# A change to a kernel

A Trainium2 kernel in raw Bass. Each change is traced through the code before it is run; then its result is given, and at the end why.

## The inputs

From the reference program:

~~~python
kernel_name = 'mk_prb_d1_jaxref_r8_bf320b'
_drawn_inputs = setup_inputs
def setup_inputs(seed: int=0):
    np.random.seed(seed)
    _w = jnp.asarray
    def _L0_attn_setup():
        import jax, jax.numpy as jnp
        import numpy as np
        B, S, D, H = (2, 256, 256, 16)
        HD = D // H
        NEG = jnp.float32(-1000000000.0)
        key = jax.random.key(seed)
        ks = jax.random.split(key, 6)
        slopes = np.array([2 ** (-8.0 * (i + 1) / H) for i in range(H)], dtype=np.float32)
        return {'hidden_states': jax.random.normal(ks[0], (B, S, D), jnp.float32), 'qkv_w': jax.random.normal(ks[1], (3 * D, D), jnp.float32) * (1.0 / np.sqrt(D)), 'qkv_b': jax.random.normal(ks[2], (3 * D,), jnp.float32) * 0.01, 'out_w': jax.random.normal(ks[3], (D, D), jnp.float32) * (1.0 / np.sqrt(D)), 'out_b': jax.random.normal(ks[4], (D,), jnp.float32) * 0.01, 'alibi_slopes': jnp.asarray(slopes)}
    _L0_attn_in = _L0_attn_setup()
    def _L0_ffn_setup():
        import jax, jax.numpy as jnp
        import numpy as np
        B, S, H = (1, 128, 256)
        F = 128
        E = 16
        K = 2
        NS = 1
        ROUTE_SCALE = 1.0
        key = jax.random.key(seed)
        ks = jax.random.split(key, 8)
        def w(k, shape, fan_in):
            return jax.random.normal(k, shape, jnp.float32) * fan_in ** (-0.5)
        return {'hidden_states': jax.random.normal(ks[0], (B, S, H), jnp.float32), 'gate_w': w(ks[1], (H, E), H), 'expert_bias': jnp.zeros((E,), jnp.float32), 'shared_gate_w': w(ks[2], (H, F * NS), H), 'shared_up_w': w(ks[3], (H, F * NS), H), 'shared_down_w': w(ks[4], (F * NS, H), F * NS), 'experts_gate_up': w(ks[5], (E, H, 2 * F), H), 'experts_down': w(ks[6], (E, F, H), F)}
    _L0_ffn_in = _L0_ffn_setup()
    _d = {'L0_attn_hidden_states': _L0_attn_in['hidden_states'], 'L0_attn_qkv_w': _L0_attn_in['qkv_w'], 'L0_attn_qkv_b': _L0_attn_in['qkv_b'], 'L0_attn_out_w': _L0_attn_in['out_w'], 'L0_attn_out_b': _L0_attn_in['out_b'], 'L0_attn_alibi_slopes': _L0_attn_in['alibi_slopes'], 'L0_ffn_gate_w': _L0_ffn_in['gate_w'], 'L0_ffn_expert_bias': _L0_ffn_in['expert_bias'], 'L0_ffn_shared_gate_w': _L0_ffn_in['shared_gate_w'], 'L0_ffn_shared_up_w': _L0_ffn_in['shared_up_w'], 'L0_ffn_shared_down_w': _L0_ffn_in['shared_down_w'], 'L0_ffn_experts_gate_up': _L0_ffn_in['experts_gate_up'], 'L0_ffn_experts_down': _L0_ffn_in['experts_down']}
    _x0 = _d['L0_attn_hidden_states']
    _d['L0_attn_hidden_states'] = jax.random.normal(jax.random.fold_in(jax.random.key(seed), 1), (2, 1024, 256), dtype=_x0.dtype)
    del _x0
    return _d
def setup_inputs(seed=0):
    import zlib
    import numpy as np
    out = dict(_drawn_inputs(seed))
    spreads = {'L0_ffn_expert_bias': (0.0, 0.1)}
    factors = {'L0_attn_qkv_b': 5.958, 'L0_attn_out_b': 7.617}
    for name, (base, spread) in spreads.items():
        noise = np.random.default_rng([zlib.crc32(name.encode()), seed]).standard_normal(out[name].shape)
        drawn = base * np.exp(spread * noise) if base else spread * noise
        out[name] = jnp.asarray(drawn.astype(out[name].dtype))
    for name, factor in factors.items():
        out[name] = (out[name] * factor).astype(out[name].dtype)
    return out
~~~

## The kernel

This version passes the check below. Parts that the changes do not touch are left out, as marked.

~~~python
from contextlib import ExitStack
import numpy as np
import concourse.bass as bass
import concourse.mybir as mybir
F32 = mybir.dt.float32
F32R = mybir.dt.float32r
BF16 = mybir.dt.bfloat16
I32 = mybir.dt.int32
ALU = mybir.AluOpType
ACT = mybir.ActivationFunctionType
AX = mybir.AxisListType
P = 128
B, S, D, H = 2, 1024, 256, 16
HD = D // H
T = B * S
TT = T // P
KC = D // P
E, F, K_TOP = 16, 128, 2
NT = (K_TOP * T + E * (P - 1)) // P + 1
NT = -(-NT // 4) * 4
SLOTS = NT * P
HG = 4
NG = B * H // HG
QT = S // P
CH = 512
NEG = -1.0e30
LN_EPS = 1e-5
Q_PARTS = (0, 0, 0, 1, 1, 2)
K_PARTS = (0, 1, 2, 0, 1, 0)
AUX0 = 6 * HD
N_ALIBI = 12
N0 = AUX0 + N_ALIBI
K_MAX = N0
K_EXP = N0 + 3
N_AUX = K_EXP - AUX0
AUXP = H // 2 * N_AUX
STEPS = [(qc, kb) for qc in range(2) for kb in range(4 * qc + 4)]
NS = len(STEPS)
def max_pieces():
    out = [(0, 0, 4), (1, 0, 2), (1, 2, 2)]
    for qt in range(2, QT):
        out += [(qt, j, 1) for j in range(HG)]
    return out
PIECES = max_pieces()
NP = len(PIECES) + 1
RING = 4
EARLY = 7
def schedule():
    items = [("exp", s, j) for s in range(NS) for j in range(HG)]
    exp_cost = [CH - max(0, STEPS[s][1] * P - STEPS[s][0] * CH) + 230 for _, s, _ in items]
    pieces = []
    for (ahead, ps), (start, end) in WINDOWS:
        cost = [(1 + PIECES[p][0]) * P * PIECES[p][2] + 200 if p < NP - 1 else 100 for p in ps]
        pieces += [(start + (end - start) * sum(cost[:n]) / sum(cost), ahead, p) for n, p in enumerate(ps)]
    pieces.sort()
    out, now = [], 0
    for item, cost in zip(items, exp_cost):
        out.append(item)
        if item[2] == OUT_AFTER:
            out.append(("out", item[1]))
        now += cost / sum(exp_cost)
        while pieces and pieces[0][0] <= now:
            out.append(("max", *pieces.pop(0)[1:]))
    return out + [("max", *x[1:]) for x in pieces]
FIRST_HALF = 11
WINDOWS = [((1, range(EARLY, FIRST_HALF)), (0.0, 0.17)), ((1, range(FIRST_HALF, NP)), (0.17, 0.84)),
           ((2, range(EARLY)), (0.85, 1.0))]
OUT_AFTER = 2
ORDER = schedule()
FINAL = ([("divide", n) for n in range(2 * NG - 2)] + [("project", t) for t in range(QT)]
         + [("divide", n) for n in range(2 * NG - 2, 2 * NG)] + [("project", t) for t in range(QT, B * QT)])
BESIDE = 2 * NG - 2 + QT
def constants():
    bf = mybir.dt.np(BF16)
    k = np.arange(P)
    above = np.where(k[None, :] > k[:, None], NEG, 0.0)
    pos = np.arange(S)
    a, b, one = pos // 8 * 8, pos % 8, np.ones(S)
    tq = np.stack([one, a, one, b] * 3 + [one] * 3)
    tk = np.stack([a, one, b, one] * 3 + [one] * 3)
    coef = np.zeros((N_AUX, 2, 4), np.float32)
    for r in range(N_ALIBI):
        if r % 2 == 0:
            coef[r, 0, r // 4] = 1
            coef[r, 1, 3] = 1
        else:
            coef[r, 0, 3] = 1
            coef[r, 1, r // 4] = -1
    coef[N_ALIBI:, 1, 3] = 1
    e = np.arange(E)
    row = np.concatenate([E - e, (e[None, :] < e[:, None]).ravel(), np.tile(P * e, E), np.repeat(np.arange(NT), E)])
    sel = np.zeros((P, P), np.float32)
    for m in range(P):
        sel[m // 32 * 32 + HD, m] = 1
    perm = np.zeros((P, P), np.float32)
    perm[k, k // (P // 2) * (P // 2) + k % HD * HG + k // HD % HG] = 1
    lower = (k[:, None] < k[None, :]).astype(np.float32)
    return {
        "c_ident": np.eye(P, dtype=np.float32),
        "c_perm": perm,
        "c_bf": np.concatenate([np.eye(P), above, above.T, lower, np.ones((P, P))], 1).astype(bf),
        "c_pos": np.tile(np.concatenate([tq, tk], 1), (H // 2, 1)).astype(bf),
        "c_coef": np.tile(coef.reshape(N_AUX, 8), (H // 2, 1)),
        "c_sel": sel,
        "c_row": row.astype(np.float32),
    }
def build(nc, x, qkv_w, qkv_b, out_w, out_b, slopes, gate_w, ebias, sg_w, su_w, sd_w, e_gu, e_dn,
          c_ident, c_perm, c_bf, c_pos, c_coef, c_sel, c_row, y):
    ctx = ExitStack()
    with ctx:
        def sb(name, shape, dt=F32):
            return ctx.enter_context(nc.sbuf_tensor(name, shape, dt))
        def sem(name):
            return ctx.enter_context(nc.semaphore(name))
        x_sb = sb("x_sb", [P, TT, D])
        wo_t = sb("wo_t", [P, H // HG, D])
        ident = sb("ident", [P, P])
        cbf = sb("cbf", [P, 5 * P], BF16)
        sel = sb("sel", [P, P])
        v_sb = sb("v_sb", [P, NG, QT, HG * HD])
        yg = sb("yg", [P, 4, D])
        mx = sb("mx", [P, 2, HG * QT])
        nr = sb("nr", [HG * QT, 2, 3, P], BF16)
        nrf = sb("nrf", [HG * QT, 2, P])
        slot_i = sb("slot_i", [P, K_TOP, TT], I32)
        eid = sb("eid", [P, NT], I32)
        gates = sb("gates", [P, K_TOP, TT])
        mv_pad = sb("mv_pad", [P, 12])
        vg = sb("vg", [P, 2, QT, HG, 32])
        ps = ctx.enter_context(nc.psum_tensor("ps", [P, 8 * CH], F32))
        with nc.sbuf_tensor("xh", [P, KC, T], F32R) as xh, nc.sbuf_tensor("xl", [P, KC, T], F32R) as xl:
            pass
        qs = sb("qs", [P, 2, HG, S], BF16)
        ks = sb("ks", [P, 2, HG, S], BF16)
        with ExitStack() as early:
            def tmp(name, shape, dt=F32):
                return early.enter_context(nc.sbuf_tensor(name, shape, dt))
            xn = tmp("xn", [P, TT, D])
            with ExitStack() as first:
                parts = first.enter_context(nc.sbuf_tensor("parts", [P, RING, 3, CH], BF16))
                part_r = first.enter_context(nc.sbuf_tensor("part_r", [P, RING, CH], F32))
# ... lines 142 to 180 left out
            with ExitStack() as first:
                te_h = first.enter_context(nc.sbuf_tensor("te_h", [P, 2, F], F32))
                hh = first.enter_context(nc.sbuf_tensor("hh", [P, 2, F], F32))
            with nc.sbuf_tensor("logits_t", [E, T], F32) as logits_t:
                pass
            th = tmp("th", [P, 2, CH])
            hsh = tmp("hsh", [P, 2, CH])
            with ExitStack() as first:
                def now(name, shape, dt=F32):
                    return first.enter_context(nc.sbuf_tensor(name, shape, dt))
                w_nat = now("w_nat", [P, 6, D])
                wo_nat = now("wo_nat", [P, KC, H // HG, HG, 32])
                pos_t = now("pos_t", [AUXP, 2 * S], BF16)
                aux = now("aux", [AUXP, 4, S], BF16)
            w_dn = tmp("w_dn", [P, E, D])
            x_in = tmp("x_in", [P, 4, D])
            xt = tmp("xt", [P, 2, KC, P])
        pt = sb("pt", [P, 2, HG, CH])
        inv = sb("inv", [P, 2, CH])
        ot = sb("ot", [P, NG, S])
        def bank(n, w=CH, m=P):
            return ps[0:m, n * CH:n * CH + w]
        idb = cbf[:, 0:P]
        mask_q = cbf[:, P:2 * P]
        mask_k = cbf[:, 2 * P:3 * P]
        qkd = nc.dram_tensor("qk_parts", [2, 3, NG, HD, HG, S], BF16, kind="Internal").ap()
        auxd = nc.dram_tensor("aux_rows", [2, NG, HG, N_AUX, S], BF16, kind="Internal").ap()
        xsd = nc.dram_tensor("sorted_tokens", [SLOTS, D], F32, kind="Internal").ap()
        ysd = nc.dram_tensor("sorted_outputs", [SLOTS, D], F32, kind="Internal").ap()
        s_x = [sem(f"x_loaded{i}") for i in range(4)]
        s_w = sem("w_loaded")
        s_c = sem("consts_loaded")
        s_wo = sem("wo_loaded")
        s_ws = sem("small_weights_loaded")
        s_wgu = sem("expert_gate_up_loaded")
        s_wdn = sem("expert_down_loaded")
        s_zero = sem("zeroed")
# ... lines 218 to 256 left out
        s_dn = sem("tile_out_ready")
        s_yo = sem("tile_out_evacuated")
        s_ys = [sem(f"tile_out_stored{i}") for i in range(4)]
        s_ga = [sem(f"rows_gathered{i}") for i in range(4)]
        s_gw = sem("rows_weighed")
        s_gad = sem("rows_added")
        s_ld = [[[sem(f"{side}_half{half}_loaded{p}") for p in range(2)] for half in range(2)] for side in "qk"]
        s_first = [[[sem(f"first_{side}_half{half}_loaded{p}") for p in range(2)] for half in range(2)] for side in "qk"]
        s_vg = sem("vg_ready")
        s_mxr = sem("max_scores_ready")
        s_mxf = sem("max_slot_freed")
        s_nstep = sem("neg_step")
        s_n = sem("neg_ready")
        s_nl = [sem(f"neg_loaded{p}") for p in range(2)]
        s_st = sem("scores_ready")
        s_exp = sem("exp_done")
        s_pv = sem("pv_done")
        s_ev = sem("out_evacuated")
        s_fin = sem("final_step_ready")
        s_inv = sem("final_bank_freed")
        s_dv = sem("divided")
        s_y = sem("y_stored")
        block = ctx.enter_context(nc.Block())
        JOBS = ([("w", kc, c) for kc in range(KC) for c in range(3)] + [("o", oc, 0) for oc in range(2)]
                + [("b", 0, 0)] + [("x", n, 0) for n in range(TT // 2)]
                + [("g", n, 0) for n in range(T // CH)] + [("r", 0, 0)]
                + [("qk", fc, tc) for tc in range(2) for fc in range(4)] + [("k", 0, 0)]
                + [("qk", fc, tc) for tc in range(2, 4) for fc in range(4)] + [("v", n, 0) for n in range(TT // 2)])
        at = {kind: next(n for n, j in enumerate(JOBS) if j[0] == kind) for kind in ("x", "g")}
        X0, G0 = at["x"], at["g"]
        QKJ = [n for n, j in enumerate(JOBS) if j[0] == "qk"]
        NJ, NQK = len(JOBS), len(QKJ)
        HI_OF = [sum(j[0] in ("w", "x", "qk") for j in JOBS[:n + 1]) for n in range(NJ)]
        OUT_BANK = 3
        EXP_CREDIT, PV_CREDIT, MX_CREDIT = 3, 2, 2
        DMA = 16
        N_CONST = 10
        LOADS = 4
        SC = HD ** -0.5
        def load(queue, side, g, par, half, loaded):
            dst, order, done = (qs, ks)[side], (Q_PARTS, K_PARTS)[side], loaded[side][half][par]
            cols = slice(half * CH, (half + 1) * CH)
            for t0, n in ((0, 3), (3, 2), (5, 1)):
                p0 = order[t0]
                if side == 0:
                    src = qkd[0, p0:p0 + 1, bass.ds(g, 1), :, :, cols].rearrange("n g d j s -> (g n) d j s")
                    src = src.broadcast_to([n, HD, HG, CH])
                else:
                    src = qkd[1, 0:n, bass.ds(g, 1), :, :, cols].rearrange("n g d j s -> (g n) d j s")
                queue.dma_start(dst[HD * t0:HD * (t0 + n), par, :, cols], src).then_inc(done, DMA)
            rows = (N_ALIBI, N_AUX)[side]
            queue.dma_start(dst[AUX0:AUX0 + rows, par, :, cols],
                         auxd[side, bass.ds(g, 1), :, 0:rows, cols].rearrange("g j r s -> r (g j) s")
                         ).then_inc(done, DMA)
        @block.sync
        def _(sp):
# ... lines 313 to 333 left out
            for i in range(NQK):
                _, fc, tc = JOBS[QKJ[i]]
                side, g0 = fc // 2, tc // 2 * 4 + fc % 2 * 2
                cols = slice(tc % 2 * CH, (tc % 2 + 1) * CH)
                sp.wait_ge(s_res, i + 1)
                sp.dma_start(qkd[side, :, g0:g0 + 2, :, :, cols].rearrange("n g d j s -> (g d j) n s"),
                             parts[:, i % RING, :, :]).then_inc(s_parts[i % RING], DMA)
            for stored in s_parts:
# ... lines 342 to 344 left out
            def load_tile(k, u):
                sp.dma_start(x_in[:, u, :], xsd[bass.ds(k * P, P), :]).then_inc(s_xin[u], DMA)
            def store_tile(k, u):
                sp.wait_ge(s_yo, k + 1)
                sp.dma_start(ysd[bass.ds(k * P, P), :], y_out[:, u, :]).then_inc(s_ys[u], DMA)
            for k in range(4):
                load_tile(k, k)
            def store_neg(g, par):
                sp.wait_ge(s_n, g + 1)
                for r in range(3):
                    sp.dma_start(qs[N0 + r:N0 + r + 1, par, :, :].rearrange("o j (t c) -> o (j t) c", c=P),
                                 nr[:, par, r, :]).then_inc(s_nl[par], DMA)
            def next_tile(k, u):
                sp.wait_ge(s_tx, k - 3)
                load_tile(k, u)
# ... lines 360 to 367 left out
                store_tile(k, k % 4)
            store_neg(0, 0)
            def group(g, par, ahead):
                if ahead >= 2:
                    sp.wait_ge(s_st, g * (HG * NS) + HG * 4)
                    load(sp, 0, g + 2, par, 0, s_ld)
                    sp.wait_ge(s_st, g * (HG * NS) + HG * 8)
                    load(sp, 1, g + 2, par, 0, s_ld)
                if ahead >= 1:
                    store_neg(g + 1, 1 - par)
                if ahead >= 2:
                    sp.wait_ge(s_st, g * (HG * NS) + HG * NS)
                    load(sp, 0, g + 2, par, 1, s_ld)
                    load(sp, 1, g + 2, par, 1, s_ld)
            with sp.Fori(0, NG // 2 - 1) as i:
                group(i * 2, 0, 2)
                group(i * 2 + 1, 1, 2)
            group(NG - 2, 0, 1)
            yv = y.rearrange("b (t p) d -> p (b t) d", p=P)
            for t in range(TT):
                sp.wait_ge(s_inv, FINAL.index(("project", t)) + 1)
                sp.dma_start(yv[:, t, :], x_sb[:, t, :]).then_inc(s_y, DMA)
            sp.wait_ge(s_y, DMA * TT)
        @block.gpsimd
        def _(pool):
            g_ = nc.gpsimd
            step = [0]
            def link(ins):
                ins.then_inc(s_pool, 1)
                step[0] += 1
                pool.wait_ge(s_pool, step[0])
            g_.memset(y_out[:, :, :], 0.0).then_inc(s_zero, 1)
            g_.memset(wo_nat[:, :, :, :, :], 0.0).then_inc(s_zero, 1)
            g_.memset(eps_t[:, :], LN_EPS).then_inc(s_zero, 1)
            g_.memset(mv_pad[:, 0:1], 0.0).then_inc(s_pv, PV_CREDIT)
            g_.memset(mv_pad[:, 1:2], 0.0).then_inc(s_ev, 1)
            for n in range(8):
                g_.memset(mv_pad[:, 3 + n:4 + n], 0.0).then_inc(s_ld[n // 4][n // 2 % 2][n % 2], LOADS * DMA)
            link(g_.memset(vg[:, :, :, :, :], 0.0))
            link(g_.memset(vg[:, :, :, :, HD:HD + 1], 1.0))
            pool.wait_ge(s_c, DMA * N_CONST)
            g_.tensor_copy(qkb_row[:, :].rearrange("p (g d j) -> p g j d", j=HG, d=HD),
                           qkb_in[:, :].rearrange("p (g j d) -> p g j d", j=HG, d=HD)).then_inc(s_bias, 1)
            link(g_.tensor_copy(sl[:, 0, :], slope_in[:, :]))
            link(g_.tensor_tensor(slr[:, 1, :], slope_in[:, :], sl[:, 0, :], ALU.subtract))
# ... lines 413 to 415 left out
            for side in range(2):
                c = coef_t[:, 4 * side:4 * side + 4]
                link(g_.tensor_scalar(cq[:, side, :], sl[:, 0, :], c[:, 0:1], c[:, 3:4], ALU.mult, ALU.add))
                for k in (1, 2):
                    link(g_.tensor_scalar(slr[:, 0, :], sl[:, k, :], c[:, k:k + 1], None, ALU.mult))
                    link(g_.tensor_tensor(cq[:, side, :], cq[:, side, :], slr[:, 0, :], ALU.add))
            pool.wait_ge(s_slot, 1)
            pool.wait_ge(s_clear, NT // 4 * DMA)
            for t in range(TT):
                for k in range(K_TOP):
                    g_.indirect_dma_start(out=xsd, out_offset=bass.IndirectOffsetOnAxis(ap=slot_i[:, k, t:t + 1], axis=0),
                                          in_=xn[:, t, :], in_offset=None).then_inc(s_scat, DMA)
            def copy_v(g, par):
                g_.tensor_copy(vg[:, par, :, :, 0:HD],
                               v_sb[:, bass.ds(g, 1), :, :].rearrange("p g t (j d) -> p (g t) j d", d=HD)
                               ).then_inc(s_vg, 1)
            pool.wait_ge(s_free, NJ)
            copy_v(0, 0)
            copy_v(1, 1)
            pool.wait_ge(s_sh, TT // 2)
            for stored in s_parts:
                pool.wait_ge(stored, DMA * NQK // RING)
            for g in range(2):
                for half in range(2):
                    load(pool, 0, g, g, half, s_first)
                    load(pool, 1, g, g, half, s_first)
            for u in range(4):
                pool.wait_ge(s_ys[u], NT // 4 * DMA)
            pool.wait_ge(s_sha, TT // 2)
            def copy_next(i, par):
                pool.wait_ge(s_pv, PV_CREDIT + i * (2 * NS) + NS * (par + 1))
                copy_v(i * 2 + par + 2, par)
            def gather(n):
                t, k = n // K_TOP, n % K_TOP
                g_.indirect_dma_start(out=yg[:, n % 4, :], out_offset=None, in_=ysd,
                                      in_offset=bass.IndirectOffsetOnAxis(ap=slot_i[:, k, t:t + 1], axis=0)
                                      ).then_inc(s_ga[n % 4], DMA)
            for n in range(3):
                gather(n)
            for n in range(K_TOP * TT):
                if n == K_TOP * TT // 2:
                    copy_next(0, 0)
                if n + 3 < K_TOP * TT:
                    if n >= 1:
                        pool.wait_ge(s_gad, n)
                    gather(n + 3)
                t, k = n // K_TOP, n % K_TOP
                pool.wait_ge(s_ga[n % 4], DMA * (n // 4 + 1))
                g_.tensor_scalar(yg[:, n % 4, :], yg[:, n % 4, :], gates[:, k, t:t + 1], None, ALU.mult
                                 ).then_inc(s_gw, 1)
                pool.wait_ge(s_gw, n + 1)
                if n >= 1:
                    pool.wait_ge(s_gad, n)
                g_.tensor_tensor(x_sb[:, t, :], x_sb[:, t, :], yg[:, n % 4, :], ALU.add).then_inc(s_gad, 1)
            copy_next(0, 1)
            with pool.Fori(1, NG // 2 - 1) as i:
                for par in range(2):
                    copy_next(i, par)
        @block.scalar
        def _(act):
            sc = nc.scalar
            act.dma_start(ident[:, :], c_ident).then_inc(s_id, DMA)
            act.dma_start(perm[:, :], c_perm).then_inc(s_id, DMA)
            for dst, src in ((cbf, c_bf), (pos_t, c_pos), (coef_t, c_coef), (sel, c_sel)):
                act.dma_start(dst[:, :], src).then_inc(s_c, DMA)
            for half in range(2):
                heads = slopes[half * H // 2:(half + 1) * H // 2].rearrange("(h o) -> h o", o=1)
                act.dma_start(slope_in[:, half:half + 1], heads.unsqueeze(1).broadcast_to([H // 2, N_AUX, 1])
                              ).then_inc(s_c, DMA)
            act.dma_start(qkb_in[:, :], qkv_b[0:2 * D].rearrange("(c p) -> c p", p=P)).then_inc(s_c, DMA)
            act.dma_start(vb[:, :], qkv_b[2 * D:3 * D].partition_broadcast(P)).then_inc(s_c, DMA)
            act.dma_start(row[:, :], c_row.partition_broadcast(P)).then_inc(s_c, DMA)
            act.dma_start(eb[:, :], ebias.partition_broadcast(P)).then_inc(s_c, DMA)
            act.wait_ge(s_zero, 2)
            for oc in range(KC):
                act.dma_start(wo_nat[:, oc, :, :, 0:HD].rearrange("p g j d -> p (g j) d"),
                              out_w[oc * P:(oc + 1) * P, :].rearrange("p (h d) -> p h d", d=HD)).then_inc(s_wo, DMA)
            act.dma_start(wo_nat[:, :, 0, 0, HD:HD + 1].rearrange("p c o -> p (c o)"),
                          out_b.rearrange("(c p) -> p c", p=P), allow_slow_non_contiguous=True).then_inc(s_wo, DMA)
            act.dma_start(gw[:, :, :], gate_w.rearrange("(c p) e -> p c e", p=P)).then_inc(s_ws, DMA)
# ... lines 496 to 498 left out
            def high(n):
                kind, a, b = JOBS[n]
                src = bank(n % 8)
                if kind in ("w", "x", "qk", "r"):
                    act.wait_ge(s_job, n + 1)
# ... lines 504 to 512 left out
                elif kind == "qk":
                    i = QKJ.index(n)
                    if i == 0:
                        act.wait_ge(s_qkb, 2)
# ... lines 517 to 521 left out
            def middle(i):
                act.wait_ge(s_free, QKJ[i] + 1)
                sc.activation(parts[:, i % RING, 1, :], part_r[:, i % RING, :], ACT.Copy).then_inc(s_mid, 1)
# ... lines 525 to 537 left out
            for c in range(4):
                act.wait_ge(s_g1, c + 1)
                if c >= 2:
                    act.wait_ge(s_h, c - 1)
                sc.activation(th[:, c % 2, :], bank(2 * c), ACT.Tanh, scale=0.5).then_inc(s_th, 1)
            def evacuate_x(k, v):
                act.wait_ge(s_tx, k + 1)
                sc.activation(xt[:, v, :, :], bank(v, KC * P).rearrange("p (c n) -> p c n", c=KC), ACT.Copy
                              ).then_inc(s_xt, 1)
            def tile_tanh(k, v):
                act.wait_ge(s_gu, k + 1)
                sc.activation(te_h[:, v, :], bank(2 + v, F), ACT.Tanh, scale=0.5).then_inc(s_tt, 1)
            def tile_step(k, u, left):
                v = u % 2
                act.wait_ge(s_tht, k + 1)
                sc.activation(ht[:, v, :], bank(4 + v, P), ACT.Copy).then_inc(s_ht, 1)
                if left > 2:
                    tile_tanh(k + 2, v)
                if left > 3:
                    evacuate_x(k + 3, 1 - v)
# ... lines 558 to 568 left out
            def exps(g, s, par):
                qc, kb = STEPS[s]
                lo = max(0, kb * P - qc * CH)
                for j in range(HG):
                    n = HG * s + j
                    act.wait_ge(s_st, g * (HG * NS) + n + 1)
                    if j == 0:
                        act.wait_ge(s_pv, g * NS + s + 1)
                    sc.activation(pt[:, s % 2, j, lo:CH], bank(n % 3)[:, lo:CH], ACT.Exp).then_inc(s_exp, 1)
            def evacuate(g, qc):
                act.wait_ge(s_pv, PV_CREDIT + g * NS + (4 if qc == 0 else NS))
                sc.activation(ot[:, bass.ds(g, 1), qc * CH:(qc + 1) * CH].rearrange("p g s -> p (g s)"),
                              bank(OUT_BANK), ACT.Copy).then_inc(s_ev, 1)
            def pair(g):
                for s in range(2 * NS):
                    par, st = s // NS, s % NS
                    exps(g + par, st, par)
                    if st == 4:
                        evacuate(g + par, 0)
                    if s == NS:
                        evacuate(g, 1)
                evacuate(g + 1, 1)
# ... lines 591 to 594 left out
        def _(dve):
# ... lines 596 to 604 left out
            def last_part(i):
                dve.wait_ge(s_mid, i + 1)
                v.tensor_tensor(parts[:, i % RING, 2, :], part_r[:, i % RING, :], parts[:, i % RING, 1, :],
                                ALU.subtract).then_inc(s_res, 1)
            def low(n):
# ... lines 610 to 612 left out
                if kind == "w":
                    dve.wait_ge(s_hi, HI_OF[n])
                    v.scalar_tensor_tensor(wl[:, a, b * D:(b + 1) * D], src[:, 0:D], SC if b == 0 else 1.0,
                                           wh[:, a, b * D:(b + 1) * D], ALU.mult, ALU.subtract).then_inc(s_free, 1)
                elif kind == "o":
                    v.tensor_copy(wo_t[:, :, a * P:(a + 1) * P],
                                  src.rearrange("p (g n) -> p g n", n=P)).then_inc(s_free, 1)
                elif kind == "b":
                    v.tensor_scalar(qkb[:, 0:2], src[:, 0:2], SC, None, ALU.mult).then_inc(s_qkb, 1)
                    v.tensor_copy(qkb[:, 2:4], src[:, 2:4]).then_inc(s_qkb, 1)
                    dve.wait_ge(s_qkb, 2)
# ... lines 624 to 652 left out
            def then(ins):
                ins.then_inc(s_r, 1)
                steps[0] += 1
                dve.wait_ge(s_r, steps[0])
            def over_e(ap):
                return ap.unsqueeze(2).broadcast_to([P, TT, E])
            def over_t(ap):
                return ap.unsqueeze(1).broadcast_to([P, TT, E])
# ... lines 661 to 687 left out
            def place():
# ... lines 689 to 705 left out
                then(v.reduce_sum(eid_f[:, :], et, axis=AX.X))
                v.tensor_scalar(eid[:, :], eid_f[:, :], float(E - 1), None, ALU.min).then_inc(s_free, 1)
            for n in range(X0):
                low(n)
            dve.wait_ge(s_std, 1)
            v.reciprocal(rstd[:, :], std[:, :]).then_inc(s_ln, 1)
            dve.wait_ge(s_ln, 2 * TT + 1)
            for t in range(TT):
                v.tensor_scalar(xn[:, t, :], x_sb[:, t, :], mv[:, t, 0:1], rstd[:, t:t + 1],
                                ALU.subtract, ALU.mult).then_inc(s_xn, 1)
            for n in range(X0, G0):
                low(n)
# ... lines 718 to 721 left out
            for n in range(4):
                side, half = n // 2, n % 2
                v.tensor_scalar(aux[:, n, :], pos_t[:, side * S:(side + 1) * S], cq[:, side, half:half + 1], None,
                                ALU.mult).then_inc(s_aux, 1)
            for n in range(G0, NJ):
                low(n)
# ... lines 728 to 738 left out
            for n in range(TT // 2):
                dve.wait_ge(s_sh, n + 1)
                xs = x_sb[:, 2 * n:2 * n + 2, :].rearrange("p t d -> p (t d)")
                v.tensor_tensor(xs, xs, bank(n), ALU.add).then_inc(s_sha, 1)
            def tile_hidden(k, w):
                dve.wait_ge(s_tt, k + 1)
                v.scalar_tensor_tensor(te_h[:, w, :], te_h[:, w, :], 1.0, bank(2 + w, F), ALU.add, ALU.mult
                                       ).then_inc(s_tstep, 1)
                dve.wait_ge(s_tstep, k + 1)
                v.scalar_tensor_tensor(hh[:, w, :], te_h[:, w, :], 0.5, ps[:, (2 + w) * CH + F:(2 + w) * CH + 2 * F],
                                       ALU.mult, ALU.mult).then_inc(s_hh, 1)
            def tile_step(k, u, left, stored):
                dve.wait_ge(s_dn, k + 1)
                if stored is not None:
                    dve.wait_ge(s_ys[u], stored)
                v.tensor_copy(y_out[:, u, :], bank(6 + u % 2, D)).then_inc(s_yo, 1)
                if left > 2:
                    tile_hidden(k + 2, u % 2)
            for k in range(2):
                tile_hidden(k, k)
            for u in range(4):
                tile_step(u, u, 4, None)
            with dve.Fori(1, NT // 4 - 1) as i:
                for u in range(4):
# ... lines 763 to 765 left out
            def maxima(g, par, p):
                n = g * NP + p
                qt, j0, nj = PIECES[p]
                w = (qt + 1) * P
                dve.wait_ge(s_mxr, n + 1)
                src = ps[:, (4 + 2 * (p % 2)) * CH:(4 + 2 * (p % 2)) * CH + nj * w].rearrange("p (j w) -> p j w", j=nj)
                dst = mx[:, par, :].rearrange("p (j t) -> p j t", j=HG)[:, j0:j0 + nj, qt]
                last = v.reduce_max(dst, src, axis=AX.X)
                last.then_inc(s_mxf, 1)
            def negate(g, par):
                dve.wait_ge(s_mxr, (g + 1) * NP)
                src = bank(6, P, HG * QT)
                v.tensor_scalar(nr[:, par, 0, :], src, -1.0, None, ALU.mult).then_inc(s_nstep, 1)
                dve.wait_ge(s_nstep, g * 2 + 1)
                v.scalar_tensor_tensor(nrf[:, par, :], src, -1.0, nr[:, par, 0, :], ALU.mult,
                                       ALU.subtract).then_inc(s_mxf, 1)
                dve.wait_ge(s_mxf, MX_CREDIT + (g + 1) * NP)
                v.tensor_copy(nr[:, par, 1, :], nrf[:, par, :]).then_inc(s_nstep, 1)
                dve.wait_ge(s_nstep, g * 2 + 2)
                v.tensor_tensor(nr[:, par, 2, :], nrf[:, par, :], nr[:, par, 1, :], ALU.subtract).then_inc(s_n, 1)
            def beside(g, par, ahead):
                for dg, p in [x[1:] for x in ORDER if x[0] == "max"]:
                    if dg > ahead:
                        continue
                    q = (par + dg) % 2
                    if p == NP - 1:
                        negate(g + dg, q)
                    else:
                        maxima(g + dg, q, p)
            for p in range(NP - 1):
                maxima(0, 0, p)
            negate(0, 0)
            for p in range(EARLY):
                maxima(1, 1, p)
            with dve.Fori(0, NG // 2 - 1) as i:
                for par in range(2):
                    beside(i * 2 + par, par, 2)
            beside(NG - 2, 0, 1)
            dve.wait_ge(s_gad, K_TOP * TT)
            for m, (kind, n) in enumerate(FINAL):
                dve.wait_ge(s_fin, m + 1)
                if kind == "divide":
                    v.reciprocal(inv[:, n % 2, :], bank(4 + m % 4)).then_inc(s_inv, 1)
                    dve.wait_ge(s_inv, m + 1)
                    o = ot[:, n // 2, n % 2 * CH:(n % 2 + 1) * CH]
                    v.tensor_tensor(o, o, inv[:, n % 2, :], ALU.mult).then_inc(s_dv, 1)
                else:
                    v.tensor_tensor(x_sb[:, n, :], x_sb[:, n, :], bank(4 + m % 4, D), ALU.add).then_inc(s_inv, 1)
        @block.tensor
        def _(pe):
            te = nc.tensor
            def split_product(out, sides, first=True, last=True):
                ops = [(l, r) for (ah, al, bh, bl) in sides for l, r in ((al, bh), (ah, bl), (ah, bh))]
                for k, (l, r) in enumerate(ops):
                    ins = te.matmul(out, l, r, start=k == 0, stop=k == len(ops) - 1)
                return ins
            pe.wait_ge(s_id, 2 * DMA)
            for n, (kind, a, b) in enumerate(JOBS):
                out = bank(n % 8)
                if n >= 8:
                    pe.wait_ge(s_free, n - 7)
                if kind == "w":
                    pe.wait_ge(s_w, DMA)
                    for k in range(2):
                        ins = te.matmul(out[:, k * P:(k + 1) * P], w_nat[:, 2 * b + k, a * P:(a + 1) * P],
                                        (perm, perm, ident)[b][:, :], start=True, stop=True)
                elif kind == "o":
                    pe.wait_ge(s_wo, 3 * DMA)
                    for hg in range(H // HG):
                        ins = te.transpose(out[:, hg * P:(hg + 1) * P],
                                           wo_nat[:, a, hg, :, :].rearrange("p j d -> p (j d)"), ident[:, :])
                elif kind == "b":
                    pe.wait_ge(s_bias, 1)
                    ins = te.transpose(out[:, 0:4], qkb_row[:, :], ident[0:4, 0:4])
                elif kind == "x":
                    pe.wait_ge(s_xn, 2 * a + 2)
                    for k in range(4):
                        ins = te.transpose(out[:, k * P:(k + 1) * P],
                                           xn[:, 2 * a + k // 2, k % 2 * P:(k % 2 + 1) * P], ident[:, :])
                elif kind == "g":
# ... lines 846 to 851 left out
                    for k, (l, r) in enumerate(ops):
                        ins = te.matmul(out[0:E, :], l, r, start=k == 0, stop=k == len(ops) - 1)
                elif kind == "r":
                    pe.wait_ge(s_free, n)
                    for t in range(TT):
                        ins = te.transpose(out[:, t * E:(t + 1) * E], logits_t[:, t * P:(t + 1) * P],
                                           ident[0:E, 0:E])
                elif kind == "k":
                    pe.wait_ge(s_c, DMA * N_CONST)
                    pe.wait_ge(s_picked, 1)
                    for t in range(TT):
                        te.matmul(out[:, TT * E:TT * E + E], cbf[:, 4 * P:5 * P], picked[:, t, :],
                                  start=t == 0, stop=t == TT - 1)
                    te.matmul(out[:, 0:TT * E], cbf[:, 3 * P:4 * P], picked[:, :, :].rearrange("p t e -> p (t e)"),
# ... lines 866 to 880 left out
            def shared_down(c):
                pe.wait_ge(s_h, c + 1)
                for t in range(4):
                    ins = te.matmul(ps[:, 2 * c * CH + t * D:2 * c * CH + (t + 1) * D],
                                    hsh[:, c % 2, t * P:(t + 1) * P], wsd[:, :], start=True, stop=True)
                    if t % 2:
                        ins.then_inc(s_sh, 1)
# ... lines 888 to 897 left out
            def tile_in(k, u, need):
                pe.wait_ge(s_xin[u], need)
                for c in range(KC):
                    ins = te.transpose(ps[:, (u % 2) * CH + c * P:(u % 2) * CH + (c + 1) * P],
                                       x_in[:, u, c * P:(c + 1) * P], ident[:, :])
                ins.then_inc(s_tx, 1)
            def expert_of(k):
                return pe.value_load(eid[0:1, bass.ds(k, 1)], min_val=0, max_val=E - 1)
            def gate_up(k, w):
                e = expert_of(k)
                pe.wait_ge(s_xt, k + 1)
                for c in range(KC):
                    ins = te.matmul(bank(2 + w, 2 * F), xt[:, w, c, :],
                                    w_gu[:, bass.ds(e, 1), c, :].rearrange("p o f -> p (o f)"),
                                    start=c == 0, stop=c == KC - 1)
                ins.then_inc(s_gu, 1)
            def tile_step(k, u, left, need):
                w = u % 2
                pe.wait_ge(s_hh, k + 1)
                te.transpose(bank(4 + w, P), hh[:, w, :], ident[:, :]).then_inc(s_tht, 1)
                if left > 2:
                    gate_up(k + 2, w)
                if left > 3:
                    tile_in(k + 3, (u + 3) % 4, need)
                e = expert_of(k)
                pe.wait_ge(s_ht, k + 1)
                te.matmul(bank(6 + w, D), ht[:, w, :], w_dn[:, bass.ds(e, 1), :].rearrange("p o f -> p (o f)"),
                          start=True, stop=True).then_inc(s_dn, 1)
# ... lines 926 to 939 left out
            def max_scores(g, par, p):
                pe.wait_ge(s_mxf, g * NP + p + 1)
                base = (4 + 2 * (p % 2)) * CH
                if p == NP - 1:
                    pe.wait_ge(s_mxf, MX_CREDIT + g * NP + NP - 1)
                    te.transpose(bank(6, P, HG * QT), mx[:, par, :], ident[:, :]).then_inc(s_mxr, 1)
                    return
                qt, j0, nj = PIECES[p]
                w = (qt + 1) * P
                for j in range(j0, j0 + nj):
                    at = base + (j - j0) * w
                    q = qs[0:K_MAX, par, j, qt * P:(qt + 1) * P]
                    for c in range(0, w, CH):
                        e = min(w, c + CH)
                        te.matmul(ps[:, at + c:at + e], q, ks[0:K_MAX, par, j, c:e], start=True, stop=e < w)
                    ins = te.matmul(ps[:, at + w - P:at + w], idb, mask_q, start=False, stop=True)
                ins.then_inc(s_mxr, 1)
            def exp_scores(g, s, par, heads):
                qc, kb = STEPS[s]
                lo = max(0, kb * P - qc * CH)
                diag = kb * P >= qc * CH
                for j in heads:
                    n = HG * s + j
                    pe.wait_ge(s_exp, g * (HG * NS) + n + 1)
                    out = bank(n % 3)
                    ins = te.matmul(out[:, lo:CH], ks[0:K_EXP, par, j, kb * P:(kb + 1) * P],
                                    qs[0:K_EXP, par, j, qc * CH + lo:(qc + 1) * CH], start=True, stop=not diag)
                    if diag:
                        ins = te.matmul(out[:, lo:lo + P], idb, mask_k, start=False, stop=True)
                    ins.then_inc(s_st, 1)
            def weigh(g, s, par):
                qc, kb = STEPS[s]
                lo = max(0, kb * P - qc * CH)
                pe.wait_ge(s_exp, EXP_CREDIT + g * (HG * NS) + HG * (s + 1))
                if kb == 0:
                    pe.wait_ge(s_ev, g * 2 + qc + 1)
                for j in range(HG):
                    ins = te.matmul(ps[32 * j:32 * j + 32, OUT_BANK * CH + lo:(OUT_BANK + 1) * CH], vg[:, par, kb, j, :],
                                    pt[:, s % 2, j, lo:CH], start=kb == 0, stop=kb == 4 * qc + 3,
                                    tile_position=(0, 32 * j))
                ins.then_inc(s_pv, 1)
            def final(m):
                kind, n = FINAL[m]
                if m == 0:
                    pe.wait_ge(s_mxf, MX_CREDIT + NG * NP)
                if m >= 4:
                    pe.wait_ge(s_inv, m - 3)
                if kind == "divide":
                    pe.wait_ge(s_ev, n + 2)
                    ins = te.matmul(bank(4 + m % 4), sel[:, :], ot[:, n // 2, n % 2 * CH:(n % 2 + 1) * CH],
                                    start=True, stop=True)
                else:
                    pe.wait_ge(s_dv, NG * (n // QT + 1))
                    for hg in range(H // HG):
                        ins = te.matmul(bank(4 + m % 4, D), ot[:, n // QT * 4 + hg, n % QT * P:(n % QT + 1) * P],
                                        wo_t[:, hg, :], start=hg == 0, stop=hg == 3)
                ins.then_inc(s_fin, 1)
            def pair(g, last, count):
                beside = 0
                for par in range(2):
                    pe.wait_ge(s_nl[par], count * (3 * DMA))
                    pe.wait_ge(s_vg, g + par + 1)
                    for kind, a, b in [(*x, 0)[:3] for x in ORDER]:
                        if kind == "exp":
                            exp_scores(g + par, a, par, [b])
                            if last and par:
                                while beside * HG * NS < (HG * a + b - 6) * BESIDE:
                                    final(beside)
                                    beside += 1
                        elif kind == "out" and a + par:
                            weigh(g + par - (a == 0), (a - 1) % NS, par - (a == 0))
                        elif kind == "max" and not (last and a + par > 1):
                            q = (par + a) % 2
                            if b in (0, FIRST_HALF):
# ... lines 1014 to 1024 left out
            for side in range(2):
                pe.wait_ge(s_first[side][1][1], LOADS * DMA)
            with pe.Fori(0, NG // 2 - 1) as i:
                pair(i * 2, False, i + 1)
            beside = pair(NG - 2, True, NG // 2)
            for m in range(beside, len(FINAL)):
                final(m)
NAMES = {
# ... lines 1033 to 1037 left out
def kernel(**inputs):
    import concourse.bacc as bacc
    from concourse.bass_utils import run_bass_kernel_spmd
    nc = bacc.Bacc("TRN2", target_bir_lowering=False, num_devices=1)
    arrays = {short: np.ascontiguousarray(inputs[name]) for name, short in NAMES.items()}
    arrays.update(constants())
    args = [nc.dram_tensor(k, a.shape, mybir.dt.from_np(a.dtype), kind="ExternalInput").ap()
            for k, a in arrays.items()]
    out = nc.dram_tensor("y", (B, S, D), F32, kind="ExternalOutput").ap()
    build(nc, *args, out)
    return run_bass_kernel_spmd(nc, [arrays], core_ids=[0]).results[0]["y"]
~~~

## The check

Each version is built for the chip and then run in the instruction-level simulator with its race detector on. The run must end, and the outputs must be finite and agree with the reference within bounds. A version can fail by a data race, a semaphore race, a deadlock, NaN or inf, wrong values, a read of memory that it has not written, or a refusal by the build. The simulator fills memory that was never written with NaN and refuses most reads of bytes that still belong to an earlier tile.

## Change 1, to the kernel above

~~~diff
--- before.py
+++ after.py
@@ -69,7 +69,8 @@
 ORDER = schedule()
 FINAL = ([("divide", n) for n in range(2 * NG - 2)] + [("project", t) for t in range(QT)]
          + [("divide", n) for n in range(2 * NG - 2, 2 * NG)] + [("project", t) for t in range(QT, B * QT)])
-BESIDE = 2 * NG - 2 + QT
+BESIDE = 2 * NG - 2 + 3
+SUMS_AT = BESIDE + 1
 def constants():
     bf = mybir.dt.np(BF16)
     k = np.arange(P)
@@ -89,9 +90,7 @@
     coef[N_ALIBI:, 1, 3] = 1
     e = np.arange(E)
     row = np.concatenate([E - e, (e[None, :] < e[:, None]).ravel(), np.tile(P * e, E), np.repeat(np.arange(NT), E)])
-    sel = np.zeros((P, P), np.float32)
-    for m in range(P):
-        sel[m // 32 * 32 + HD, m] = 1
+    sel = (np.arange(P)[None, :] // 32 == np.arange(HG)[:, None]).astype(np.float32)
     perm = np.zeros((P, P), np.float32)
     perm[k, k // (P // 2) * (P // 2) + k % HD * HG + k // HD % HG] = 1
     lower = (k[:, None] < k[None, :]).astype(np.float32)
@@ -116,7 +115,7 @@
         wo_t = sb("wo_t", [P, H // HG, D])
         ident = sb("ident", [P, P])
         cbf = sb("cbf", [P, 5 * P], BF16)
-        sel = sb("sel", [P, P])
+        sel = sb("sel", [HG, P])
         v_sb = sb("v_sb", [P, NG, QT, HG * HD])
         yg = sb("yg", [P, 4, D])
         mx = sb("mx", [P, 2, HG * QT])
@@ -196,7 +195,8 @@
             x_in = tmp("x_in", [P, 4, D])
             xt = tmp("xt", [P, 2, KC, P])
         pt = sb("pt", [P, 2, HG, CH])
-        inv = sb("inv", [P, 2, CH])
+        sums = sb("sums", [P, 2, NG, HG * S // P])
+        inv = sb("inv", [HG, NG, S])
         ot = sb("ot", [P, NG, S])
         def bank(n, w=CH, m=P):
             return ps[0:m, n * CH:n * CH + w]
@@ -272,9 +272,11 @@
         s_exp = sem("exp_done")
         s_pv = sem("pv_done")
         s_ev = sem("out_evacuated")
+        s_sums = sem("sums_spread")
+        s_rec = sem("sums_inverted")
+        s_invd = [sem(f"inverted_sums_in_rows{g}") for g in range(NG)]
         s_fin = sem("final_step_ready")
         s_inv = sem("final_bank_freed")
-        s_dv = sem("divided")
         s_y = sem("y_stored")
         block = ctx.enter_context(nc.Block())
         JOBS = ([("w", kc, c) for kc in range(KC) for c in range(3)] + [("o", oc, 0) for oc in range(2)]
@@ -383,6 +385,10 @@
                 group(i * 2, 0, 2)
                 group(i * 2 + 1, 1, 2)
             group(NG - 2, 0, 1)
+            for g in range(NG):
+                sp.wait_ge(s_rec, max(0, g - (NG - 3)) + 1)
+                sp.dma_start(inv[:, g, :].rearrange("j (c s) -> j c s", s=HG * S // P), sums[:, 1, g, :]
+                             ).then_inc(s_invd[g], DMA)
             yv = y.rearrange("b (t p) d -> p (b t) d", p=P)
             for t in range(TT):
                 sp.wait_ge(s_inv, FINAL.index(("project", t)) + 1)
@@ -467,10 +473,20 @@
                 if n >= 1:
                     pool.wait_ge(s_gad, n)
                 g_.tensor_tensor(x_sb[:, t, :], x_sb[:, t, :], yg[:, n % 4, :], ALU.add).then_inc(s_gad, 1)
+            def spread_sums(g):
+                pool.wait_ge(s_ev, g * 2 + 3)
+                pool.dma_start(sums[:, 0, bass.ds(g, 1), :].rearrange("p g s -> p (g s)"),
+                               ot[HD::32, bass.ds(g, 1), :].rearrange("j g (c s) -> j (g c) s", s=HG * S // P)
+                               ).then_inc(s_sums, DMA)
             copy_next(0, 1)
+            for g in range(2):
+                spread_sums(g)
             with pool.Fori(1, NG // 2 - 1) as i:
                 for par in range(2):
                     copy_next(i, par)
+                    spread_sums(i * 2 + par)
+            for g in range(NG - 2, NG):
+                spread_sums(g)
         @block.scalar
         def _(act):
             sc = nc.scalar
@@ -801,14 +817,19 @@
                 for par in range(2):
                     beside(i * 2 + par, par, 2)
             beside(NG - 2, 0, 1)
+            def invert(g0, g1):
+                dve.wait_ge(s_sums, g1 * DMA)
+                v.reciprocal(sums[:, 1, g0:g1, :], sums[:, 0, g0:g1, :]).then_inc(s_rec, 1)
+            invert(0, NG - 2)
+            invert(NG - 2, NG - 1)
             dve.wait_ge(s_gad, K_TOP * TT)
             for m, (kind, n) in enumerate(FINAL):
+                if m == SUMS_AT:
+                    invert(NG - 1, NG)
                 dve.wait_ge(s_fin, m + 1)
                 if kind == "divide":
-                    v.reciprocal(inv[:, n % 2, :], bank(4 + m % 4)).then_inc(s_inv, 1)
-                    dve.wait_ge(s_inv, m + 1)
                     o = ot[:, n // 2, n % 2 * CH:(n % 2 + 1) * CH]
-                    v.tensor_tensor(o, o, inv[:, n % 2, :], ALU.mult).then_inc(s_dv, 1)
+                    v.tensor_tensor(o, o, bank(4 + m % 4), ALU.mult).then_inc(s_inv, 1)
                 else:
                     v.tensor_tensor(x_sb[:, n, :], x_sb[:, n, :], bank(4 + m % 4, D), ALU.add).then_inc(s_inv, 1)
         @block.tensor
@@ -985,11 +1006,12 @@
                 if m >= 4:
                     pe.wait_ge(s_inv, m - 3)
                 if kind == "divide":
-                    pe.wait_ge(s_ev, n + 2)
-                    ins = te.matmul(bank(4 + m % 4), sel[:, :], ot[:, n // 2, n % 2 * CH:(n % 2 + 1) * CH],
+                    pe.wait_ge(s_invd[n // 2], DMA)
+                    ins = te.matmul(bank(4 + m % 4), sel[:, :], inv[:, n // 2, n % 2 * CH:(n % 2 + 1) * CH],
                                     start=True, stop=True)
                 else:
-                    pe.wait_ge(s_dv, NG * (n // QT + 1))
+                    if n % QT == 0:
+                        pe.wait_ge(s_inv, FINAL.index(("divide", NG * (n // QT + 1) - 1)) + 1)
                     for hg in range(H // HG):
                         ins = te.matmul(bank(4 + m % 4, D), ot[:, n // QT * 4 + hg, n % QT * P:(n % QT + 1) * P],
                                         wo_t[:, hg, :], start=hg == 0, stop=hg == 3)
~~~

### Trace

1. Hunks, in order.
- `BESIDE` goes from 22 to 17 and `SUMS_AT` = 18 is new.
- `sel` becomes a 4 × 128 selector, in both the constant and the SBUF tensor.
- `sums` [128, 2, 8, 32] fp32 is new, `inv` becomes [4, 8, 1024], and `ot` moves up.
- Semaphores `s_sums`, `s_rec` and eight `s_invd` come in; `s_dv` goes.
- SP gains eight DMAs from `sums[:, 1, g]` to `inv[:, g]`.
- Pool gains `spread_sums(g)`, a DMA from four rows of `ot` to `sums[:, 0, g]`.
- DVE gains `invert`; a divide becomes one multiply by a PSUM bank.
- PE's divide broadcasts `inv` through `sel`; project waits on `s_inv`.

2. Constants. NG = 2·16/4 = 8, so FINAL holds divides 0–13 at m = 0–13, projects 0–7 at m = 14–21, divides 14 and 15 at m = 22 and 23, then projects 8–15 at m = 24–31. HG·NS = 48. In the last pair, `while beside * HG * NS < (HG * a + b - 6) * BESIDE` ends at 41·17 = 697, so finals 0–14 run beside the scores and the rest run after them. `SUMS_AT` = 18 lies between projects, ahead of m = 22.

3. Space. `sums` is 2 KiB per partition and `inv` grows from 4 to 32 KiB. The live set beside them is about 16 (`x_sb`) + 16 (`v_sb`) + 32 (`qs`, `ks`) + 8 (`vg`) + 14 of small tensors, plus `pt` 16 and `ot` 32. With the new 34 KiB the sum is near 168 KiB, against about 208 KiB usable. Space closes.

4. Does the spread keep head and position? `vg[..., HD:HD+1]` is 1.0, so the sum of head j sits in `ot` partition 32j+16, which is what `ot[HD::32]` picks: 16, 48, 80, 112. The source is [4, 32, 32] in order (j, c, s) and the destination is 128 partitions of 32, so partition 32j+c holds s values 32c to 32c+31 of head j. Later dims of the source step inside a row. The return DMA writes `inv[j, g, 32c+s]` from the same partition. The mapping closes. Unequal dim splits between the two sides already occur in `load`, where [n, HD, HG, CH] fills [HD·n, HG, CH].

5. PE operands. `sel` [4, 128] and `inv` [4, 512] share partitions 0–3; output m is the row m//32 of `inv`, one bank of 512 fp32. The multiply takes one SBUF and one PSUM input, which the Trainium skill's PSUM page allows. `sel` is loaded by `dst[:, :], src` with matching [4, 128] shapes. Legal.

6. Waits on `s_ev`. The memset credit gives 1; `evacuate(g, 0)` makes 2g+2 and `evacuate(g, 1)` makes 2g+3. `spread_sums` waits for 2g+3: g=0 at 3, g=5 at 13, g=7 at 17. Both halves are written first. The loop covers g = 2–5, with 0, 1 before it and 6, 7 after it. All eight run once.

7. Deadlock? `invert(6, 7)` needs the spread of g=6, hence `evacuate(6, 1)`, which ACT issues at step 12 of the last pair. PE's `final(0)` waits `s_invd[0]`, which needs only s_rec 1 and so the first six spreads. `final(12)` comes once 576 < (x−6)·17, at x = 40, long after step 12. DVE at m = 18 waits for 128, while up to there PE needs `s_inv` from DVE only through m−4, and the final weigh does not depend on `s_rec`. SP's waits are 1 for g = 0–5, 2 for g = 6, 3 for g = 7, matching three inverts. No cycle appears.

8. Removed `s_dv`. Project 0 waits for `s_inv` ≥ 8 and already waits for 11; divides 0–7 are then done. Project 8 waits for FINAL index 23 + 1 = 24. `s_inv` rises once per m on DVE, so the counts agree. The DVE multiply overwrites the sum row in `ot` only after `s_invd` and `s_sums` have passed, so the spread has read it. Closed.

9. Can the increments of `s_sums` be told apart? Eight DMAs on one semaphore: `.then_inc(s_sums, DMA)`. The waits are `dve.wait_ge(s_sums, g1 * DMA)`: 96, 112, 128. Pool issues g=6 after `s_ev` ≥ 15 with no wait on `s_sums`, so g=5's DMA need not be finished. ACT, which raises `s_ev`, does not wait on `s_sums` either. No printed chain leads from the completion of spread 5 to the issue of spread 6.

10. Test of that against DVE: at its first wait, DVE has left `beside(NG - 2, 0, 1)`, which gives no upper bound on `s_ev`. The value 96 can be made of g = 0–4 in full plus increments of g=5 and g=6 mixed, or of g=6 in place of g=5. The reciprocal then reads `sums[:, 0, 5, :]` before it has landed. The same holds at 112 between g=6 and g=7; the 128 wait is the total and is sound.

11. Does one queue order the two DMAs? All are issued from Pool. The Trainium skill's DMA page says that transfers through the same engine and queue are not ordered in completion, and that two DMAs in flight on one semaphore let a wait pass early, so each in-flight slot needs its own. The other printed DMA streams follow this: `s_ga` and `s_xin` have four semaphores each, and `s_y`, `s_c`, `s_wo` are waited for only at their totals. `s_sums` breaks the pattern with waits at partial totals.

12. The second new DMA stream. `s_invd[g]` is one semaphore per g with one increment of 16 and a wait at 16; sound. `s_rec` comes from DVE alone, in order.

13. Moved `ot`. It now starts about 50 KiB above the start of the early region, and `sums` and `inv` lie over other early tensors. `y_out` and several early tensors are in lines left out, so whether a late store still reads bytes under `ot[:, 0]` cannot be decided here; this remains only a possibility.

14. Weighing. Layout, shapes, counts and the wait graph close. The fault met is `s_sums`: waits at 96 and 112 can be satisfied by increments of later spreads that nothing orders behind the earlier ones. In time the spreads are far apart, so values would likely be right, but an ordering check should object. The forecast is a semaphore race, with a data race from the moved buffers a weaker alternative.

Verdict before the run: it fails with a semaphore race (chance of passing: 23 in 100).

### Result

The version failed with a semaphore race.

~~~text
SemaphoreRace: Pool (I-1040) increments semaphore 195:sums_spread from 96 to 112 and is not ordered after DVE (I-2836)'s wait for it >= 96, which can be met by Pool (I-959) (incremented it to 16), Pool (I-961) (incremented it to 32), Pool (I-1002) (incremented it to 48), Pool (I-1036) (incremented it to 64), Pool (I-1002) (incremented it to 80), Pool (I-1036) (incremented it to 96) and also by Pool (I-961) (incremented it to 32), Pool (I-1002) (incremented it to 48), Pool (I-1036) (incremented it to 64), Pool (I-1002) (incremented it to 80), Pool (I-1036) (incremented it to 96) and this update: on hardware the wait may pass after either.
~~~

## Trying a fix

Steps 9 and 10 found this: DVE I-2836 is `invert(0, NG - 2)` waiting for 96; Pool I-1040 is spread 6, raising `sums_spread` from 96 to 112. Each wait must count only its own spreads, so the semaphore is split. The 112 wait has the same slip against spread 7.

~~~diff
--- before.py
+++ after.py
@@ -273,5 +273,5 @@
         s_pv = sem("pv_done")
         s_ev = sem("out_evacuated")
-        s_sums = sem("sums_spread")
+        s_sums = [sem(f"sums_spread{n}") for n in range(3)]
         s_rec = sem("sums_inverted")
         s_invd = [sem(f"inverted_sums_in_rows{g}") for g in range(NG)]
@@ -474,9 +474,9 @@
                     pool.wait_ge(s_gad, n)
                 g_.tensor_tensor(x_sb[:, t, :], x_sb[:, t, :], yg[:, n % 4, :], ALU.add).then_inc(s_gad, 1)
-            def spread_sums(g):
+            def spread_sums(g, batch=0):
                 pool.wait_ge(s_ev, g * 2 + 3)
                 pool.dma_start(sums[:, 0, bass.ds(g, 1), :].rearrange("p g s -> p (g s)"),
                                ot[HD::32, bass.ds(g, 1), :].rearrange("j g (c s) -> j (g c) s", s=HG * S // P)
-                               ).then_inc(s_sums, DMA)
+                               ).then_inc(s_sums[batch], DMA)
             copy_next(0, 1)
             for g in range(2):
@@ -487,5 +487,5 @@
                     spread_sums(i * 2 + par)
             for g in range(NG - 2, NG):
-                spread_sums(g)
+                spread_sums(g, g - (NG - 3))
         @block.scalar
         def _(act):
@@ -819,5 +819,5 @@
             beside(NG - 2, 0, 1)
             def invert(g0, g1):
-                dve.wait_ge(s_sums, g1 * DMA)
+                dve.wait_ge(s_sums[max(0, g1 - (NG - 2))], (g1 - g0) * DMA)
                 v.reciprocal(sums[:, 1, g0:g1, :], sums[:, 0, g0:g1, :]).then_inc(s_rec, 1)
             invert(0, NG - 2)
~~~

Spreads 0 to 5 feed the first semaphore, waited for at its total of 96; spreads 6 and 7 each have one of their own, waited for at 16. No wait now sees a partial total, and DVE still passes all three in order. Two more semaphores should fit, since the message numbers this one 195 of 256. The risk left is a data race where the moved `ot` lies over early tensors in left-out lines, which the first fault may have hidden. Chance of passing: 80 in 100.

The patched version passed the check.

The pass confirms that splitting `s_sums` cures the fault; it was not run on a chip. No order is added and nothing of the change is given up. "The 112 wait has the same slip against spread 7" is false: PE's `final(12)` waits for `s_invd[6]`, so for DVE's second reciprocal, before it issues group 7's last weigh. The third semaphore was not needed. No left-out early tensor raised a race.

## Why change 1 failed

The deciding rule is in the Trainium skill's DMA page: transfers in flight complete in no fixed order, and a later one's increments can fill an earlier one's count. Before the change no DMA carried the sums: PE read them in `ot` after `pe.wait_ge(s_ev, n + 2)`, counted by ACT in order on top of the one credit from Pool's memset. A chip is exposed too: DVE may read sums that have not landed. The long gap between spreads makes that unlikely (not run).

The trace in hindsight. The forecast was right; steps 9 and 11 and the part of step 10 on the value 96 decided it by the real cause. Step 10 is false in "The same holds at 112 between g=6 and g=7", and step 14 repeats it in "waits at 96 and 112". In the last pair `final(12)` runs at x = 40 and waits for `s_invd[6]`. SP sends that after `s_rec` reaches 2, which follows DVE's 112 wait, and PE issues the last weigh of group 7 later still. Only 96 is ambiguous.

The same chain makes step 7 false in "the final weigh does not depend on `s_rec`": PE issues that weigh after `final(0)` to `final(14)`, whose waits on `s_invd` need `s_rec` at 1 and 2, though not at 3.

Step 3's "`pt` 16" is right: 2·4·512 fp32 elements are 16 KiB, so its sum is near 168 KiB and space closes. Step 13's "about 50 KiB" is 16 for `pt`, 2 for `sums`, 32 for `inv`. Its possibility rested on left-out lines; the patched version leaves that layout alone and passed in the simulator.

To carry over. When several DMAs share one semaphore and a wait is for a partial total, check that every later DMA on it is ordered after that wait or after the completion of the DMAs that the wait counts, following the chain through the other engines for each wait separately.
